# Transformer block: relative-position causal attention followed by a gated feed-forward network

A Trainium2 kernel in raw Bass, and a series of changes to it. Each change is traced through the code, then its result is given.

The kernel runs three stages for four batches of 1024 tokens: normalisation and projections, attention over 16 units of four heads, and `stage3`, which holds the output projection, residual, normalisation and feed-forward network. In `stage3` every engine but GpSimd walks the batches in its own `turn`, preparing batch `n + 1` and finishing batch `n - 1` while the layers of batch `n` run. Each fp32 operand of a feed-forward matmul is split into a high and a low float32r part, and TensorE sums three products per 128-row block into one of four rotating `p_z` banks. ScalarE applies the activation functions, VectorE does the gating, the splits of the hidden values and the statistics, and the sync engine loads `xres` and stores `res`. Semaphore counts with a fixed number per batch (`PRE`, `POST`, `ACTS`, `ZT`) order the engines, and `reader` names the count that frees a `p_z` bank.

## The inputs

The reference program's inputs, by name, type and shape:

~~~text
L0_attn_x: float32 [4, 1024, 128]
L0_attn_Wq: float32 [128, 128]
L0_attn_bq: float32 [128]
L0_attn_Wk: float32 [128, 128]
L0_attn_bk: float32 [128]
L0_attn_Wv: float32 [128, 128]
L0_attn_bv: float32 [128]
L0_attn_Wo: float32 [128, 128]
L0_attn_bo: float32 [128]
L0_attn_rel_key: float32 [256, 8]
L0_ffn_w1_w: float32 [512, 128]
L0_ffn_w1_s: float32 [512]
L0_ffn_w2_w: float32 [512, 128]
L0_ffn_w2_s: float32 [512]
L0_ffn_h1_w: float32 [512, 512]
L0_ffn_h1_s: float32 [512]
L0_ffn_h2_w: float32 [512, 512]
L0_ffn_h2_s: float32 [512]
L0_ffn_w3_w: float32 [128, 512]
L0_ffn_w3_s: float32 [128]
~~~

## The kernel

This version passes the check below. Parts that the changes do not touch are left out, as marked.

~~~python
import concourse.bass as bass
from concourse import mybir
from contextlib import ExitStack
F32 = mybir.dt.float32
F32R = mybir.dt.float32r
BF16 = mybir.dt.bfloat16
ALU = mybir.AluOpType
ACT = mybir.ActivationFunctionType
AX = mybir.AxisListType
B, S, E = 4, 1024, 128
HD, H = 8, 16
P = 256
HID = 512
TOK = B * S
BLK = 128
NB = S // BLK
HG = 4
UNITS = B * H // HG
PARTS = 3
ROWS = PARTS * PARTS * HD
KROWS = 96
EPS = 1e-5
SCALE = float(HD) ** -0.5
MASKED = -1.0e30
GROUPS = [(0,), (1, 7), (2, 6), (3, 5), (4,)]
NG = len(GROUPS)
STEPS = NG * HG
RCH = 16
CHUNKS = 2 * BLK // RCH
HALF = CHUNKS // 2
QB = HG * NB
BG = H // HG
UNIT_QK = PARTS * HD * HG * S
KINDS = 3
BIASCOLS = QB * KINDS * BLK
FC = 512
NC = S // FC
NT = FC // 128
NZ = 4
HC = HID // 128
def is_first(u):
    return isinstance(u, int) and u == 0
def ap(handle, offset, dims):
    return bass.AP(handle, offset, dims)
# ... lines 45 to 55 left out
def build(nc, ctx, x, Wq, bq, Wk, bk, Wv, bv, Wo, bo, rel, w1, s1, w2, s2, h1, sh1, h2, sh2, w3, s3, out):
    def sb(name, shape, dt=F32, where=ctx):
        return where.enter_context(nc.sbuf_tensor(name, shape, dt))
    def ps(name, shape, where=ctx):
        return where.enter_context(nc.psum_tensor(name, shape, F32))
    def sem(name):
        return ctx.enter_context(nc.semaphore(name))
    q_dram = nc.dram_tensor("q_dram", [UNITS, PARTS, HD, HG, S], BF16, kind="Internal")
    k_dram = nc.dram_tensor("k_dram", [UNITS, HD, PARTS, HG, S], BF16, kind="Internal")
    m_dram = nc.dram_tensor("m_dram", [UNITS, PARTS, HG, S], BF16, kind="Internal")
    v_dram = nc.dram_tensor("v_dram", [B, BG, 128, NB, HG, 32], F32, kind="Internal")
    g_dram = nc.dram_tensor("g_dram", [HD, PARTS, P], BF16, kind="Internal")
    gx_dram = nc.dram_tensor("gx_dram", [HD, 2], F32, kind="Internal")
# ... lines 69 to 118 left out
    LNS = 5
    PRT = 14
    with nc.Block() as block:
        @block.sync
        def _(sp):
            for dst, src in ((wq_sb[:, :], Wq), (wk_sb[:, :], Wk), (wv_sb[:, :], Wv),
# ... lines 125 to 128 left out
                             (rel_t[:, :], ap(rel.tensor, 0, [[1, HD], [HD, P]]))):
                sp.dma_start(dst, src).then_inc(s_par, 16)
            sp.dma_start(xin[:, :, :], ap(x.tensor, 0, [[E, 128], [128 * E, NB], [1, E]])).then_inc(s_xin, 16)
            sp.wait_ge(s_gs, 8)
            sp.dma_start(g_dram.ap(), rel_p[:, :, :]).then_inc(s_gst, 16)
# ... lines 134 to 141 left out
            def batch(b, first):
                sp.wait_ge(s_xh, b + 1)
                nxt = (b + 1) % B
                sp.dma_start(xin[:, :, :], ap(x.tensor, nxt * (S * E), [[E, 128], [128 * E, NB], [1, E]])).then_inc(s_xin, 16)
                sp.wait_ge(s_vst, b + 1)
                for g in range(BG):
# ... lines 148 to 169 left out
        def _(pool):
            def step(ins, n):
                ins.then_inc(s_pool, 1)
                pool.wait_ge(s_pool, n)
            step(nc.gpsimd.memset(rel_w[64:KROWS, :], 0.0), 1)
            step(nc.gpsimd.memset(ident[:, :], 0.0), 2)
            step(nc.gpsimd.memset(hmask[:, :], 1.0), 3)
            step(nc.gpsimd.memset(v_st[:, :, :, HD:32], 0.0), 4)
            step(nc.gpsimd.affine_select(out=ident[:, :], in_=ident[:, :], compare_op=ALU.not_equal, fill=1.0,
                                         base=0, pattern=[[-1, 128]], channel_multiplier=1), 5)
            step(nc.gpsimd.affine_select(out=hmask[:, :], in_=hmask[:, :], compare_op=ALU.is_ge, fill=0.0,
                                         base=0, pattern=[[-HD, H]], channel_multiplier=1), 6)
            step(nc.gpsimd.affine_select(out=hmask[:, :], in_=hmask[:, :], compare_op=ALU.is_ge, fill=0.0,
                                         base=HD - 1, pattern=[[HD, H]], channel_multiplier=-1), 7)
            step(nc.gpsimd.memset(v_st[:, :, :, HD:HD + 1], 1.0), 8)
        @block.vector
        def _(dve):
            dve.wait_ge(s_par, 8 * 16)
            nc.vector.tensor_tensor(kb_c[:, :], bk_c[:, :], r0_c[:, :], ALU.add).then_inc(s_gs, 1)
            nc.vector.tensor_scalar(rel_s[:, :], rel_t[:, :], rel_t[:, 0:1], None, ALU.subtract).then_inc(s_gs, 1)
            dve.wait_ge(s_gs, 2)
            nc.vector.tensor_reduce(out=gx[:, 0:1], in_=rel_s[:, :], op=ALU.max, axis=AX.X).then_inc(s_gs, 1)
            nc.vector.tensor_reduce(out=gx[:, 1:2], in_=rel_s[:, :], op=ALU.min, axis=AX.X).then_inc(s_gs, 1)
            nc.vector.tensor_copy(rel_p[:, 0, :], rel_s[:, :]).then_inc(s_gs, 1)
            dve.wait_ge(s_gs, 5)
# ... lines 195 to 201 left out
            def batch(b, first):
                def ln_wait(k):
                    dve.wait_ge(s_ln, b * LNS + k)
# ... lines 205 to 214 left out
                ln_wait(2)
                nc.vector.tensor_scalar(var_e[:, :], mv[:, :, 1], EPS, None, ALU.add).then_inc(s_ln, 1)
                dve.wait_ge(s_std, b + 1)
                nc.vector.reciprocal(rstd[:, :], std[:, :]).then_inc(s_ln, 1)
# ... lines 219 to 228 left out
                dve.wait_ge(s_kf, b + 1)
                nc.vector.tensor_reduce(out=k_ext[:, 0:1], in_=kf[:, :], op=ALU.max, axis=AX.X).then_inc(s_part, 1)
                nc.vector.tensor_reduce(out=k_ext[:, 1:2], in_=kf[:, :], op=ALU.min, axis=AX.X).then_inc(s_part, 1)
                dve.wait_ge(s_qf, b + 1)
                nc.vector.tensor_scalar(q_pos[:, :], qf[:, :], 0.0, None, ALU.max).then_inc(s_part, 1)
                nc.vector.tensor_scalar(q_neg[:, :], qf[:, :], 0.0, None, ALU.min).then_inc(s_part, 1)
                part_wait(2)
                nc.vector.tensor_tensor(k_ext[:, :], k_ext[:, :], g_ext[:, :], ALU.add).then_inc(s_part, 1)
# ... lines 237 to 265 left out
        def _(act):
            act.wait_ge(s_gs, 1)
            act.wait_ge(s_par, 8 * 16)
            def batch(b, first):
                act.wait_ge(s_ln, b * LNS + 3)
                nc.scalar.activation(std[:, :], var_e[:, :], ACT.Sqrt).then_inc(s_std, 1)
                if not first:
                    act.wait_ge(s_v, b)
                for j in range(2):
                    act.wait_ge(s_tr, b * 2 + j + 1)
                    nc.scalar.activation(xT[:, j * 512:(j + 1) * 512], p_tr[:, j * 512:(j + 1) * 512],
                                         ACT.Identity).then_inc(s_xT, 1)
                act.wait_ge(s_q, b + 1)
                if not first:
                    act.wait_ge(s_part, b * PRT)
                nc.scalar.activation(qf[:, :], p_q[:, :], ACT.Identity, bias=bq_c[:, 0:1]).then_inc(s_qf, 1)
                act.wait_ge(s_k, b + 1)
                nc.scalar.activation(kf[:, :], p_k[:, :], ACT.Identity, bias=kb_c[:, 0:1]).then_inc(s_kf, 1)
                if not first:
                    act.wait_ge(s_qst, b * (16 * PARTS * BG))
                if not first:
                    act.wait_ge(s_kst, b * (16 * PARTS * BG))
                act.wait_ge(s_qf, b + 1)
                nc.scalar.activation(q_parts[:, 0, :], qf[:, :], ACT.Identity).then_inc(s_hi, 1)
                act.wait_ge(s_kf, b + 1)
                nc.scalar.activation(k_parts[:, 0, :], kf[:, :], ACT.Identity).then_inc(s_hi, 1)
                act.wait_ge(s_part, b * PRT + 7)
                nc.scalar.activation(q_parts[:, 1, :], q_rest[:, :], ACT.Identity).then_inc(s_hi, 1)
                act.wait_ge(s_part, b * PRT + 8)
                nc.scalar.activation(k_parts[:, 1, :], k_rest[:, :], ACT.Identity).then_inc(s_hi, 1)
                for j in range(2):
                    act.wait_ge(s_u, b * 2 + j + 1)
                    last = nc.scalar.activation(m_neg[:, j * 512:(j + 1) * 512], p_tr[0:H, j * 512:(j + 1) * 512],
                                                ACT.Identity, scale=-1.0)
                    last.then_inc(s_hi, 1)
            turns(act, B, batch)
        @block.tensor
        def _(pe):
            pe.wait_ge(s_par, 8 * 16)
            pe.wait_ge(s_pool, 8)
            def batch(b, first):
                pe.wait_ge(s_xh, b + 1)
                if not first:
                    pe.wait_ge(s_hi, b * 6)
                for t in range(NB):
                    last = nc.tensor.transpose(p_tr[:, t * 128:(t + 1) * 128], xh[:, t, :], ident[:, :])
                    if t % 4 == 3:
                        last.then_inc(s_tr, 1)
                pe.wait_ge(s_xT, b * 2 + 2)
                if not first:
                    pe.wait_ge(s_qf, b)
                for j in range(2):
                    last = nc.tensor.matmul(p_q[:, j * 512:(j + 1) * 512], wq_sb[:, :], xT[:, j * 512:(j + 1) * 512],
                                            start=True, stop=True)
                last.then_inc(s_q, 1)
                if not first:
                    pe.wait_ge(s_kf, b)
                for j in range(2):
                    last = nc.tensor.matmul(p_k[:, j * 512:(j + 1) * 512], wk_sb[:, :], xT[:, j * 512:(j + 1) * 512],
                                            start=True, stop=True)
                last.then_inc(s_k, 1)
                if not first:
                    pe.wait_ge(s_vst, b)
                for t in range(NB):
                    last = nc.tensor.matmul(p_v[:, t * 128:(t + 1) * 128], xT[:, t * 128:(t + 1) * 128], wv_sb[:, :],
                                            start=True, stop=True)
                last.then_inc(s_v, 1)
                pe.wait_ge(s_part, b * PRT + 6)
                for j in range(2):
                    c = slice(j * 512, (j + 1) * 512)
                    nc.tensor.matmul(p_tr[0:H, c], k_sel[:, 0, :], q_pos[:, c], start=True, stop=False)
                    nc.tensor.matmul(p_tr[0:H, c], k_sel[:, 1, :], q_neg[:, c], start=False, stop=True).then_inc(s_u, 1)
            turns(pe, B, batch)
    pone.close()
# ... lines 340 to 370 left out
    ACT_CH = set(range(HALF, HALF + 4))
    NDVE = CHUNKS - len(ACT_CH)
    def dve_count(c):
        return sum(1 for k in range(c + 1) if k not in ACT_CH)
    def act_count(c):
        return sum(1 for k in range(c + 1) if k in ACT_CH)
# ... lines 377 to 394 left out
    with nc.Block() as block:
        @block.sync
        def _(sp):
            def load_qk(u, p):
                sp.dma_start(q_sb[p][0:ROWS, :], ap(q_dram, u * UNIT_QK,
                             [[HG * S, PARTS * HD], [0, PARTS], [1, HG * S]])).then_inc(t_q[p], 16)
                sp.dma_start(q_sb[p][ROWS:ROWS + PARTS, :], ap(m_dram, u * (HG * PARTS * S),
                             [[HG * S, PARTS], [1, HG * S]])).then_inc(t_q[p], 16)
                sp.dma_start(k_sb[p][0:ROWS, :], ap(k_dram, u * UNIT_QK,
                             [[0, PARTS], [HG * S, PARTS * HD], [1, HG * S]])).then_inc(t_k[p], 16)
            def load_v(u, p):
                sp.dma_start(v_sb[p][:, :, :], ap(v_dram, u * (128 * NB * HG * 32),
                             [[NB * HG * 32, 128], [HG * 32, NB], [1, HG * 32]])).then_inc(t_v[p], 16)
            sp.wait_ge(t_ones, 4)
            for p in range(2):
                load_qk(p, p)
                load_v(p, p)
            with sp.Fori(0, UNITS // 2 - 1) as i:
                for p in range(2):
                    sp.wait_ge(t_s, i * (2 * STEPS) + (p + 1) * STEPS)
                    load_qk(i * 2 + p + 2, p)
                    sp.wait_ge(t_pv, i * (2 * NG) + (p + 1) * NG)
                    load_v(i * 2 + p + 2, p)
        @block.gpsimd
        def _(pool):
            for p in range(2):
                nc.gpsimd.memset(q_sb[p][64:KROWS, :], 0.0).then_inc(t_ones, 1)
                pool.wait_ge(t_ones, 2 * p + 1)
                nc.gpsimd.memset(k_sb[p][64:KROWS, :], 1.0).then_inc(t_ones, 1)
                pool.wait_ge(t_ones, 2 * p + 2)
            def masks(n, buf, c):
                r = c * RCH
                wait_alone(pool, t_bev, n[0], t_alone)
                nc.gpsimd.affine_select(out=bias_q(buf, 2, c), in_=bias_q(buf, 0, c), compare_op=ALU.is_ge, fill=0.0,
                                        base=-1 - r, pattern=[[0, QB], [-1, RCH]], channel_multiplier=1).then_inc(t_far, 1)
                wait_alone(pool, t_far, n[1], t_alone)
                nc.gpsimd.affine_select(out=bias_q(buf, 0, c), in_=bias_q(buf, 0, c), compare_op=ALU.is_ge, fill=MASKED,
                                        base=r, pattern=[[0, QB], [1, RCH]], channel_multiplier=-1).then_inc(t_near, 1)
            for c in range(HALF):
                masks((dve_count(c), c + 1), 0, c)
            with pool.Fori(0, UNITS // 2 - 1) as i:
                for p in range(2):
                    for c in range(HALF):
                        masks((i * (2 * NDVE) + (p + 1) * NDVE + dve_count(c), i * (2 * HALF) + (p + 1) * HALF + c + 1),
                              1 - p, c)
            for c in range(HALF):
                masks(((UNITS - 1) * NDVE + dve_count(c), (UNITS - 1) * HALF + c + 1), 1, c)
        @block.tensor
        def _(pe):
# ... lines 444 to 456 left out
            def relative(before, p, c, first=False):
# ... lines 458 to 462 left out
                for k in range(RCH):
                    r = (c % HALF) * RCH + k
                    w0 = P - 1 - r if c < HALF else BLK - 1 - r
                    last = nc.tensor.matmul(bank[:, k * QB:(k + 1) * QB], rel_w[:, w0:w0 + BLK], q[:, r, :],
                                            start=True, stop=True)
                last.then_inc(t_bmm, 1)
            def copies(u_dve, u_act, c):
                if c >= 2:
                    return u_dve + dve_count(c - 2), u_act + act_count(c - 2)
                k = CHUNKS - 2 + c
                return u_dve - NDVE + dve_count(k), u_act - len(ACT_CH) + act_count(k)
            def values(need_exp, p, g, piece):
                pieces = pv_pieces(g)
                if piece >= len(pieces):
                    return
                if piece == 0:
                    pe.wait_ge(t_exp, need_exp)
                j, c, i, end = pieces[piece]
                for h in range(HG):
                    last = nc.tensor.matmul(p_o[32 * h:32 * h + 32, i:end], v_sb[p][:, j, h * 32:(h + 1) * 32],
                                            probs[(p + g) % 2][:, h, c:c + end - i],
                                            start=(j == 0), stop=(j == (3 if end <= 512 else 4)))
                if piece == len(pieces) - 1:
                    last.then_inc(t_pv, 1)
            def unit(u, p, last_unit):
                T0 = u * STEPS
                for s in range(HG, STEPS):
# ... lines 490 to 497 left out
                    if not last_unit:
                        c = s - HG
                        if c == 0:
                            pe.wait_ge(t_q[1 - p], 2 * loads_next(u, p))
                        relative(copies((u + 1) * NDVE, (u + 1) * len(ACT_CH), c), 1 - p, c)
                if last_unit:
                    values(T0 + STEPS, p, NG - 1, 0)
                else:
                    pe.wait_ge(t_k[1 - p], loads_next(u, p))
                    for s in range(HG):
# ... lines 508 to 511 left out
                for n in range(NB):
                    last = nc.tensor.transpose(p_o[:, n * BLK:(n + 1) * BLK], o_raw[:, n * BLK:(n + 1) * BLK], ident[:, :])
                last.then_inc(t_otr, 1)
            turn = [None]
            def loads(u, p):
                return turn[0] * 16 + 16
            def loads_next(u, p):
                return turn[0] * 16 + 16 + 16 * p
            pe.wait_ge(t_q[0], 32)
            for c in range(CHUNKS):
                relative(copies(0, 0, c) if c >= 2 else None, 0, c, first=c < 2)
            pe.wait_ge(t_k[0], 16)
            for s in range(HG):
                scores(s, 0, s, first=s < 2)
            turn[0] = 0
            unit(0, 0, False)
            unit(1, 1, False)
            with pe.Fori(1, UNITS // 2 - 1) as i:
                turn[0] = i
                for p in range(2):
                    unit(i * 2 + p, p, False)
            turn[0] = UNITS // 2 - 1
            unit(UNITS - 2, 0, False)
            unit(UNITS - 1, 1, True)
        @block.vector
        def _(dve):
            def add(T, p, s):
                g, h = divmod(s, HG)
                dve.wait_ge(t_s, T + 1)
                for j, col, n in tile_cols(g):
                    nb = min(KINDS, n)
                    start = h * (NB * KINDS * BLK) + j * (KINDS * BLK)
                    term = bias[p][:, start:start + nb * 512].rearrange("p (k x) -> p k x", x=512)[:, :, 0:BLK]
                    cols = p_s[s % 2][:, col:col + nb * BLK].rearrange("p (k x) -> p k x", x=BLK)
                    last = nc.vector.tensor_tensor(cols, cols, term, ALU.add)
                last.then_inc(t_add, 1)
            def copy_bank(n, buf, c):
                dve.wait_ge(t_bmm, n)
                nc.vector.tensor_copy(bias_q(buf, 0 if c < HALF else 1, c),
                                      p_b[c % 2][:, :].rearrange("p (r q) -> p q r", q=QB)).then_inc(t_bev, 1)
            def ready(u):
                dve.wait_ge(t_near, u * HALF + HALF)
                dve.wait_ge(t_bev, u * NDVE + NDVE)
                dve.wait_ge(t_beva, u * len(ACT_CH) + len(ACT_CH))
            def unit(u, p, last_unit):
                for s in range(HG, STEPS):
# ... lines 558 to 579 left out
            unit(1, 1, False)
            with dve.Fori(1, UNITS // 2 - 1) as i:
                for p in range(2):
                    unit(i * 2 + p, p, False)
            unit(UNITS - 2, 0, False)
            unit(UNITS - 1, 1, True)
        @block.scalar
        def _(act):
            def exps(u, p, s):
# ... lines 589 to 591 left out
                nc.scalar.activation(probs[(p + g) % 2][:, h, 0:width], p_s[s % 2][:, 0:width], ACT.Exp,
                                     scale=SCALE).then_inc(t_exp, 1)
            def copy_bank(n, buf, c):
                act.wait_ge(t_bmm, n)
# ... lines 596 to 622 left out
            unit(1, 1, False)
            with act.Fori(1, UNITS // 2 - 1) as i:
                for p in range(2):
                    unit(i * 2 + p, p, False)
            unit(UNITS - 2, 0, False)
            unit(UNITS - 1, 1, True)
    ptwo.close()
    two.close()
    stage3(nc, ctx, sb, ps, sem, ident, o_all, x, Wo, bo, w1, s1, w2, s2, h1, sh1, h2, sh2, w3, s3, out)
def stage3(nc, ctx, sb, ps, sem, ident, o_all, x, Wo, bo, w1, s1, w2, s2, h1, sh1, h2, sh2, w3, s3, out):
    wo_sb = sb("wo_sb", [128, 128])
    bo_b = sb("bo_b", [128, NC * NT, 128])
    s1_c, s2_c, sh1_c, sh2_c = (sb(n, [128, HC]) for n in ("s1_c", "s2_c", "sh1_c", "sh2_c"))
    s3_c = sb("s3_c", [128, 1])
    WEIGHTS = [("w1", w1, HC, E), ("w2", w2, HC, E), ("h1", h1, HC, HID), ("h2", h2, HC, HID), ("w3", w3, 1, HID)]
    whi = [sb(f"{n}_hi", [128, cols // 128, rows * 128], F32R) for n, _, rows, cols in WEIGHTS]
    wlo = [sb(f"{n}_lo", [128, cols // 128, rows * 128], F32R) for n, _, rows, cols in WEIGHTS]
    x1_all = sb("x1_all", [128, TOK])
    x1T_hi = sb("x1T_hi", [128, S], F32R)
    x1T_lo = sb("x1T_lo", [128, S], F32R)
    act_f = [sb(f"act_f{k}", [128, HC, FC]) for k in range(NC)]
    xres = sb("xres", [128, NB, 128])
    o_cur = sb("o_cur", [128, NB, 128])
    oT = sb("oT", [128, S])
    y = sb("y", [128, NB, 128])
    zT = sb("zT", [128, S])
    res = sb("res", [128, NB, 128])
    st3, st4 = (sb(n, [128, NB, 6]) for n in ("st3", "st4"))
    mv3, mv4 = (sb(n, [128, NB, 2]) for n in ("mv3", "mv4"))
    ve3, sd3, rs3, nm3, ve4, sd4, rs4 = (sb(n, [128, NB]) for n in ("ve3", "sd3", "rs3", "nm3", "ve4", "sd4", "rs4"))
    nat = ExitStack()
    wnat = [sb(f"{n}_nat", [128, rows, cols], F32, nat) for n, _, rows, cols in WEIGHTS]
    nat.close()
    hid_hi = [[sb(f"hid{k}_{l}_hi", [128, HC, FC], F32R) for l in range(2)] for k in range(NC)]
    hid_lo = [[sb(f"hid{k}_{l}_lo", [128, HC, FC], F32R) for l in range(2)] for k in range(NC)]
    p_z = [ps(f"p_z{k}", [128, FC]) for k in range(NZ)]
    p_pre = [ps(f"p_pre{k}", [128, FC]) for k in range(NC)]
    p_post = [ps(f"p_post{k}", [128, FC]) for k in range(NC)]
    a_alone = sem("a_alone")
    a_small = sem("a_small")
    a_wl = [sem(f"a_wl{n}") for n in range(len(WEIGHTS))]
    a_w = sem("a_w")
    a_whi, a_wlo = sem("a_whi"), sem("a_wlo")
    r_x = sem("r_x")
    r_oc = sem("r_oc")
    r_otr, r_oT = sem("r_otr"), sem("r_oT")
    r_y = sem("r_y")
    r_dv = sem("r_dv")
    r_sd = sem("r_sd")
    r_xtr, r_hi, r_lo = sem("r_xtr"), sem("r_hi"), sem("r_lo")
    f_z = sem("f_z")
    f_act = sem("f_act")
    f_mul = sem("f_mul")
    f_hi, f_lo = sem("f_hi"), sem("f_lo")
    w_zT, w_tr, w_dv, w_sd, w_out = sem("w_zT"), sem("w_tr"), sem("w_dv"), sem("w_sd"), sem("w_out")
    PRE, POST = 15, 6
    ACTS = 3 * HC * NC
    ZT = NC * (2 * HC + 2 * HC + 1)
    TILES = [(0, k, w, o) for k in range(NC) for o in range(HC) for w in range(2)]
    TILES += [(l, k, l + 1, o) for l in (1, 2) for k in range(NC) for o in range(HC)]
    TILES += [(3, k, 4, 0) for k in range(NC)]
    assert len(TILES) == ZT
    def split_of(l, k, o):
        return (l * NC + k) * HC + o
    def reader(idx):
        l, k, w, o = TILES[idx]
        if l == 3:
            return w_zT, NC, k
        if l == 0 and w == 1:
            return f_mul, NC * HC, k * HC + o
        return f_act, ACTS, split_of(l, k, o)
    wbanks = [(w, k, rows) for w, (_, _, rows, cols) in enumerate(WEIGHTS) for k in range(cols // 128)]
    with nc.Block() as block:
        @block.sync
        def _(sp):
            def weight(n):
                sp.dma_start(wnat[n][:, :, :], WEIGHTS[n][1].rearrange("(r p) c -> p r c", p=128)).then_inc(a_wl[n], 16)
            weight(0)
            weight(1)
            for dst, src in [(wo_sb[:, :], Wo), (bo_b[:, :, :], ap(bo.tensor, 0, [[0, 128], [0, NB], [1, 128]])),
                             (s3_c[:, :], s3.rearrange("(p a) -> p a", a=1))] + \
                    [(d[:, :], ap(v.tensor, 0, [[1, 128], [128, HC]]))
                     for d, v in ((s1_c, s1), (s2_c, s2), (sh1_c, sh1), (sh2_c, sh2))]:
                sp.dma_start(dst, src).then_inc(a_small, 16)
            def tokens(n):
                sp.dma_start(xres[:, :, :], ap(x.tensor, n * (S * E), [[E, 128], [128 * E, NB], [1, E]])).then_inc(r_x, 16)
            def store(n):
                sp.wait_ge(w_dv, n * POST + POST)
                sp.dma_start(ap(out.tensor, n * (S * E), [[E, 128], [128 * E, NB], [1, E]]),
                             res[:, :, :]).then_inc(w_out, 16)
            tokens(0)
            for n in range(2, len(WEIGHTS)):
                weight(n)
            sp.wait_ge(r_dv, 9)
            tokens(1)
            def turn(n):
                sp.wait_ge(r_dv, n * PRE + 9)
                tokens(n + 1)
                store(n - 1)
            with sp.Fori(1, B - 1) as n:
                turn(n)
            store(B - 2)
            store(B - 1)
            sp.wait_ge(w_out, 16 * B)
        @block.gpsimd
        def _(pool):
            def gather(n, first):
                if not first:
                    pool.wait_ge(r_otr, n * NC)
                src = o_all[:, bass.ds(n * (NB * 128), NB * 128)].rearrange("p (g n d) -> p n g d", g=BG, n=NB)
                nc.gpsimd.tensor_copy(o_cur[:, :, :].rearrange("p n (g d) -> p n g d", g=BG), src).then_inc(r_oc, 1)
            turns(pool, B, gather)
        @block.tensor
        def _(pe):
            def weight_bank(i):
                w, k, rows = wbanks[i]
                if k == 0:
                    pe.wait_ge(a_wl[w], 16)
                if i >= NZ:
                    pe.wait_ge(a_whi, i - NZ + 1)
                    pe.wait_ge(a_wlo, i - NZ + 1)
                for r in range(rows):
                    last = nc.tensor.transpose(p_z[i % NZ][:, r * 128:(r + 1) * 128],
                                               wnat[w][:, r, k * 128:(k + 1) * 128], ident[:, :])
                last.then_inc(a_w, 1)
            def transposes(dst, src, t0):
                for t in range(NT):
                    last = nc.tensor.transpose(dst[:, t * 128:(t + 1) * 128], src(t0 + t), ident[:, :])
                return last
            def pre_outputs(n, first):
                pe.wait_ge(r_oc, n + 1)
                if not first:
                    pe.wait_ge(r_lo, n * NC)
                for k in range(NC):
                    transposes(p_pre[k], lambda t: o_cur[:, t, :], k * NT).then_inc(r_otr, 1)
            def pre_project(n):
                for k in range(NC):
                    pe.wait_ge(r_oT, n * NC + k + 1)
                    for t in range(NT):
                        c = (k * NT + t) * 128
                        last = nc.tensor.matmul(p_pre[k][:, t * 128:(t + 1) * 128], oT[:, c:c + 128], wo_sb[:, :],
                                                start=True, stop=True)
                    last.then_inc(r_y, 1)
            def pre_hidden(n):
                pe.wait_ge(r_dv, n * PRE + PRE)
                for k in range(NC):
                    transposes(p_pre[k], lambda t: y[:, t, :], k * NT).then_inc(r_xtr, 1)
            def post_transpose(n, first):
                for k in range(NC):
                    pe.wait_ge(w_zT, n * NC + k + 1)
                    if k == 0 and not first:
                        pe.wait_ge(w_dv, n * POST)
                    transposes(p_post[k], lambda t: zT[:, t * 128:(t + 1) * 128], k * NT).then_inc(w_tr, 1)
            def layer(n, l, k, first):
                if l == 0:
                    if k == 0:
                        pe.wait_ge(r_lo, n * NC + NC)
                    hi, lo = [x1T_hi[:, k * FC:(k + 1) * FC]], [x1T_lo[:, k * FC:(k + 1) * FC]]
                else:
                    pe.wait_ge(f_lo, n * ACTS + split_of(l - 1, k, HC - 1) + 1)
                    hi, lo = ([t[k][(l + 1) % 2][:, j, :] for j in range(HC)] for t in (hid_hi, hid_lo))
                for idx, (tl, tk, w, o) in enumerate(TILES):
                    if (tl, tk) != (l, k):
                        continue
                    if idx >= NZ:
                        s, per, place = reader(idx - NZ)
                        pe.wait_ge(s, n * per + place + 1)
                    elif not first:
                        s, per, place = reader(max(i for i in range(ZT) if i % NZ == idx))
                        pe.wait_ge(s, n * per + place + 1 - per)
                    bank = p_z[idx % NZ]
                    cols = slice(o * 128, (o + 1) * 128)
                    for j in range(len(hi)):
                        nc.tensor.matmul(bank[:, :], whi[w][:, j, cols], hi[j], start=(j == 0), stop=False)
                        nc.tensor.matmul(bank[:, :], whi[w][:, j, cols], lo[j], start=False, stop=False)
                        last = nc.tensor.matmul(bank[:, :], wlo[w][:, j, cols], hi[j], start=False,
                                                stop=(j == len(hi) - 1))
                    last.then_inc(f_z, 1)
            pe.wait_ge(a_small, 7 * 16)
            weight_bank(0)
            weight_bank(1)
            pre_outputs(0, True)
            pre_project(0)
            for i in range(2, len(wbanks)):
                weight_bank(i)
            pe.wait_ge(a_wlo, len(wbanks))
            pre_hidden(0)
            def turn(n, first, last):
                if not last:
                    pre_outputs(n + 1, False)
                layer(n, 0, 0, first)
                if not first:
                    post_transpose(n - 1, isinstance(n, int) and n == 1)
                if not last:
                    pre_project(n + 1)
                layer(n, 0, 1, first)
                for l in (1, 2):
                    for k in range(NC):
                        layer(n, l, k, first)
                if not last:
                    pre_hidden(n + 1)
                for k in range(NC):
                    layer(n, 3, k, first)
            turn(0, True, False)
            turn(1, False, False)
            with pe.Fori(2, B - 1) as n:
                turn(n, False, False)
            turn(B - 1, False, True)
            post_transpose(B - 1, False)
        @block.scalar
        def _(act):
            def weight_bank(i):
                w, k, rows = wbanks[i]
                act.wait_ge(a_w, i + 1)
                nc.scalar.activation(whi[w][:, k, :], p_z[i % NZ][:, 0:rows * 128], ACT.Copy).then_inc(a_whi, 1)
            def pre_oT(n, first):
                if not first:
                    act.wait_ge(r_y, n * NC)
                for k in range(NC):
                    act.wait_ge(r_otr, n * NC + k + 1)
                    nc.scalar.activation(oT[:, k * FC:(k + 1) * FC], p_pre[k][:, :], ACT.Copy).then_inc(r_oT, 1)
            def pre_root(n, which):
                act.wait_ge(r_dv, n * PRE + (5, 12)[which])
                nc.scalar.activation(sd3[:, :], ve3[:, :], ACT.Sqrt).then_inc(r_sd, 1)
            def pre_hi(n, first):
                if not first:
                    act.wait_ge(f_z, (n - 1) * ZT + 2 * HC * NC)
                for k in range(NC):
                    act.wait_ge(r_xtr, n * NC + k + 1)
                    nc.scalar.activation(x1T_hi[:, k * FC:(k + 1) * FC], p_pre[k][:, :], ACT.Copy).then_inc(r_hi, 1)
            def activations(n, l, k, first):
                fn, sc = ((ACT.Silu, s1_c), (ACT.Gelu, sh1_c), (ACT.Gelu, sh2_c))[l]
                if l == 0 and not first:
                    act.wait_ge(f_lo, n * ACTS + split_of(2, k, HC - 1) + 1 - ACTS)
                for idx, (tl, tk, w, o) in enumerate(TILES):
                    if (tl, tk) == (l, k) and not (l == 0 and w == 1):
                        act.wait_ge(f_z, n * ZT + idx + 1)
                        nc.scalar.activation(act_f[k][:, o, :], p_z[idx % NZ][:, :], fn,
                                             scale=sc[:, o:o + 1]).then_inc(f_act, 1)
            def outputs(n, first):
                if not first:
                    act.wait_ge(w_tr, n * NC)
                for k in range(NC):
                    idx = ZT - NC + k
                    act.wait_ge(f_z, n * ZT + idx + 1)
                    nc.scalar.activation(zT[:, k * FC:(k + 1) * FC], p_z[idx % NZ][:, :], ACT.Copy,
                                         scale=s3_c[:, 0:1]).then_inc(w_zT, 1)
            def post_root(n):
                act.wait_ge(w_dv, n * POST + 3)
                nc.scalar.activation(sd4[:, :], ve4[:, :], ACT.Sqrt).then_inc(w_sd, 1)
            act.wait_ge(a_small, 7 * 16)
            weight_bank(0)
            weight_bank(1)
            pre_oT(0, True)
            pre_root(0, 0)
            for i in range(2, 6):
                weight_bank(i)
            pre_root(0, 1)
            for i in range(6, len(wbanks)):
                weight_bank(i)
            pre_hi(0, True)
            def turn(n, first, last):
                activations(n, 0, 0, first)
                if not last:
                    pre_oT(n + 1, False)
                activations(n, 0, 1, first)
                if not last:
                    pre_root(n + 1, 0)
                if not first:
                    post_root(n - 1)
                activations(n, 1, 0, first)
                activations(n, 1, 1, first)
                if not last:
                    pre_root(n + 1, 1)
                activations(n, 2, 0, first)
                activations(n, 2, 1, first)
                if not last:
                    pre_hi(n + 1, False)
                outputs(n, first)
            turn(0, True, False)
            with act.Fori(1, B - 1) as n:
                turn(n, False, False)
            turn(B - 1, False, True)
            post_root(B - 1)
        @block.vector
        def _(dve):
            def weight_bank(i):
                w, k, rows = wbanks[i]
                dve.wait_ge(a_whi, i + 1)
                nc.vector.tensor_tensor(wlo[w][:, k, :], p_z[i % NZ][:, 0:rows * 128],
                                        whi[w][:, k, :].bitcast(F32), ALU.subtract).then_inc(a_wlo, 1)
            def statistics(st, mv, ve, src, chain, base, k):
                for t in range(NB):
                    last = nc.vector.bn_stats(st[:, t, :], src(t))
                last.then_inc(chain, 1)
                wait_alone(dve, chain, base + k, a_alone)
# ... lines 919 to 921 left out
                dve.wait_ge(chain, base + k + 1)
                nc.vector.tensor_scalar(ve[:, :], mv[:, :, 1], EPS, None, ALU.add).then_inc(chain, 1)
            def pre_step(ins, n, k):
                ins.then_inc(r_dv, 1)
# ... lines 926 to 930 left out
            def x1_rows(n):
                return x1_all[:, bass.ds(n * S, S)].rearrange("p (t e) -> p t e", e=E)
            def pre_y(n, first):
                if not first:
# ... lines 935 to 958 left out
            def pre_lo(n):
                for k in range(NC):
                    c = slice(k * FC, (k + 1) * FC)
                    dve.wait_ge(r_hi, n * NC + k + 1)
                    nc.vector.tensor_tensor(x1T_lo[:, c], p_pre[k][:, :], x1T_hi[:, c].bitcast(F32),
                                            ALU.subtract).then_inc(r_lo, 1)
            def post_statistics(n):
                for k in range(NC):
                    dve.wait_ge(w_tr, n * NC + k + 1)
                statistics(st4, mv4, ve4, lambda t: p_post[t // NT][:, (t % NT) * 128:(t % NT + 1) * 128],
                           w_dv, n * POST, 1)
            def post_out(n, first):
                dve.wait_ge(w_sd, n + 1)
                nc.vector.reciprocal(rs4[:, :], sd4[:, :]).then_inc(w_dv, 1)
                dve.wait_ge(w_dv, n * POST + 4)
                if not first:
                    dve.wait_ge(w_out, n * 16)
                for t in range(NB):
                    last = nc.vector.tensor_scalar(res[:, t, :], p_post[t // NT][:, (t % NT) * 128:(t % NT + 1) * 128],
                                                   mv4[:, t, 0:1], rs4[:, t:t + 1], ALU.subtract, ALU.mult)
                last.then_inc(w_dv, 1)
                dve.wait_ge(w_dv, n * POST + 5)
                nc.vector.tensor_tensor(res[:, :, :], res[:, :, :], x1_rows(n), ALU.add).then_inc(w_dv, 1)
            def split(n, l, k, o):
                src, place = act_f[k][:, o, :], split_of(l, k, o)
                nc.vector.tensor_copy(hid_hi[k][l % 2][:, o, :], src).then_inc(f_hi, 1)
                dve.wait_ge(f_hi, n * ACTS + place + 1)
                nc.vector.tensor_tensor(hid_lo[k][l % 2][:, o, :], src, hid_hi[k][l % 2][:, o, :].bitcast(F32),
                                        ALU.subtract).then_inc(f_lo, 1)
            def gated(n, k):
                for o in range(HC):
                    idx = TILES.index((0, k, 1, o))
                    dve.wait_ge(f_z, n * ZT + idx + 1)
                    dve.wait_ge(f_act, n * ACTS + split_of(0, k, o) + 1)
                    nc.vector.scalar_tensor_tensor(out=act_f[k][:, o, :], in0=p_z[idx % NZ][:, :],
                                                   scalar=s2_c[:, o:o + 1], in1=act_f[k][:, o, :],
                                                   op0=ALU.mult, op1=ALU.mult).then_inc(f_mul, 1)
                    dve.wait_ge(f_mul, n * (NC * HC) + k * HC + o + 1)
                    split(n, 0, k, o)
            def splits(n, l, k):
                for o in range(HC):
                    dve.wait_ge(f_act, n * ACTS + split_of(l, k, o) + 1)
                    split(n, l, k, o)
            dve.wait_ge(a_small, 7 * 16)
            weight_bank(0)
            weight_bank(1)
            pre_y(0, True)
            pre_x1(0)
            for i in range(2, 6):
                weight_bank(i)
            pre_xh(0)
            for i in range(6, len(wbanks)):
                weight_bank(i)
            pre_lo(0)
            def turn(n, first, last):
                gated(n, 0)
                if not last:
                    pre_y(n + 1, False)
                gated(n, 1)
                if not first:
                    post_statistics(n - 1)
                splits(n, 1, 0)
                if not last:
                    pre_x1(n + 1)
                if not first:
                    post_out(n - 1, isinstance(n, int) and n == 1)
                splits(n, 1, 1)
                splits(n, 2, 0)
                if not last:
                    pre_xh(n + 1)
                splits(n, 2, 1)
                if not last:
                    pre_lo(n + 1)
            turn(0, True, False)
            turn(1, False, False)
            with dve.Fori(2, B - 1) as n:
                turn(n, False, False)
            turn(B - 1, False, True)
            post_statistics(B - 1)
            post_out(B - 1, False)
_INS = ['L0_attn_x', 'L0_attn_Wq', 'L0_attn_bq', 'L0_attn_Wk', 'L0_attn_bk', 'L0_attn_Wv', 'L0_attn_bv', 'L0_attn_Wo',
        'L0_attn_bo', 'L0_attn_rel_key', 'L0_ffn_w1_w', 'L0_ffn_w1_s', 'L0_ffn_w2_w', 'L0_ffn_w2_s', 'L0_ffn_h1_w',
        'L0_ffn_h1_s', 'L0_ffn_h2_w', 'L0_ffn_h2_s', 'L0_ffn_w3_w', 'L0_ffn_w3_s']
def kernel(**inputs):
    import numpy as _np
    import concourse.bacc as _bacc
    from concourse import mybir as _mybir
    from concourse.bass_utils import run_bass_kernel_spmd as _run
    nc = _bacc.Bacc("TRN2", target_bir_lowering=False, num_devices=1)
    arrays, args = {}, []
    for name in _INS:
        a = _np.ascontiguousarray(inputs[name])
        arrays[f"in_{name}_dram"] = a
        args.append(nc.dram_tensor(f"in_{name}_dram", a.shape, _mybir.dt.from_np(a.dtype), kind="ExternalInput").ap())
    args.append(nc.dram_tensor("out_dram", (B, S, E), _mybir.dt.float32, kind="ExternalOutput").ap())
    attention_ffn(nc, *args)
    r = _run(nc, [arrays], core_ids=[0])
    return r.results[0]["out_dram"]
~~~

## The check

Each version is built for the chip and then run in the instruction-level simulator with its race detector on. The run must end, and the outputs must be finite and agree with the reference within bounds. A version can fail by a data race (a PSUM bank conflict among them), a semaphore race, a deadlock, NaN or inf, wrong values, a read of memory that it has not written, or a refusal by the build. The simulator fills memory that was never written with NaN and refuses most reads of bytes that still belong to an earlier tile.

## Change 1, to the kernel above

~~~diff
--- before.py
+++ after.py
@@ -663,6 +663,8 @@
     a_wl = [sem(f"a_wl{n}") for n in range(len(WEIGHTS))]
     a_w = sem("a_w")
     a_whi, a_wlo = sem("a_whi"), sem("a_wlo")
+    a_low = sem("a_low")
+    a_sum = sem("a_sum")
     r_x = sem("r_x")
     r_oc = sem("r_oc")
     r_otr, r_oT = sem("r_otr"), sem("r_oT")
@@ -674,6 +676,7 @@
     f_act = sem("f_act")
     f_mul = sem("f_mul")
     f_hi, f_lo = sem("f_hi"), sem("f_lo")
+    f_ghi = sem("f_ghi")
     w_zT, w_tr, w_dv, w_sd, w_out = sem("w_zT"), sem("w_tr"), sem("w_dv"), sem("w_sd"), sem("w_out")
     PRE, POST = 15, 6
     ACTS = 3 * HC * NC
@@ -716,9 +719,9 @@
             sp.wait_ge(r_dv, 9)
             tokens(1)
             def turn(n):
+                store(n - 1)
                 sp.wait_ge(r_dv, n * PRE + 9)
                 tokens(n + 1)
-                store(n - 1)
             with sp.Fori(1, B - 1) as n:
                 turn(n)
             store(B - 2)
~~~

The change moves `store(n - 1)` ahead of the `r_dv` wait and `tokens(n + 1)` in the sync engine's `turn`, and declares three semaphores that nothing uses. Two things are to be checked: whether `w_dv` can reach the count that `store(n - 1)` awaits without the load that `tokens(n + 1)` issues, and whether each reload of `xres` still follows the last read of its previous contents.

In iteration n = 1 `store(0)` awaits `w_dv` at 6. `post_root(0)` awaits the third count, and `post_out(0)` makes the fourth, fifth and sixth. VectorE's `turn(1)` places `post_out(0)` behind `pre_y(2)` and `pre_x1(2)`. Those two hold the first twelve `r_dv` steps of batch 2: ScalarE's `pre_root(n + 1, 1)` awaits the twelfth and precedes `activations(n, 2, 0, first)`, whose result `splits(n, 2, 0)` needs before VectorE reaches `pre_xh(n + 1)`. A batch's reads of `xres` end by its ninth step, because `n * PRE + 9` is the count that permits a reload.

So VectorE needs batch 2's rows before `post_out(0)`, and `tokens(2)` loads them. `tokens(2)` now stands behind `store(0)`, `store(0)` needs `post_out(0)`, that follows `pre_x1(2)`, and its rows need `tokens(2)`. `w_dv` stays below 6 and the circle is closed.

The reload itself keeps its guard: `sp.wait_ge(r_dv, n * PRE + 9)` still stands directly before `tokens(n + 1)`. That order is kept, but the wait is never reached.

Verdict: it deadlocks.

Result: the version deadlocked.

~~~text
DeadlockException: Deadlock detected!
simulate(): machine quiescent with 15 timeline(s) still parked — deadlock:
  Core 0: SP waits for DVE, DVE waits for SP.
  The program has branches, so an instruction said to be still to come may never run.
  Core 0: SP is stuck at I-7898 (FusedRegOps, just before kernel.py:714): w_dv (Sem177) is 3 and must be >= 6. DVE I-7294 (Recipr
~~~

## Change 2, to the kernel above

~~~diff
--- before.py
+++ after.py
@@ -649,6 +649,9 @@
     res = sb("res", [128, NB, 128])
     st3, st4 = (sb(n, [128, NB, 6]) for n in ("st3", "st4"))
     mv3, mv4 = (sb(n, [128, NB, 2]) for n in ("mv3", "mv4"))
+    low_max = sb("low_max", [128, len(WEIGHTS)])
+    low_any = sb("low_any", [128, 1])
+    low_flag = sb("low_flag", [1, 1], mybir.dt.int32)
     ve3, sd3, rs3, nm3, ve4, sd4, rs4 = (sb(n, [128, NB]) for n in ("ve3", "sd3", "rs3", "nm3", "ve4", "sd4", "rs4"))
     nat = ExitStack()
     wnat = [sb(f"{n}_nat", [128, rows, cols], F32, nat) for n, _, rows, cols in WEIGHTS]
@@ -663,6 +666,8 @@
     a_wl = [sem(f"a_wl{n}") for n in range(len(WEIGHTS))]
     a_w = sem("a_w")
     a_whi, a_wlo = sem("a_whi"), sem("a_wlo")
+    a_low = sem("a_low")
+    a_sum = sem("a_sum")
     r_x = sem("r_x")
     r_oc = sem("r_oc")
     r_otr, r_oT = sem("r_otr"), sem("r_oT")
@@ -690,7 +695,9 @@
             return w_zT, NC, k
         if l == 0 and w == 1:
             return f_mul, NC * HC, k * HC + o
-        return f_act, ACTS, split_of(l, k, o)
+        if l == 0:
+            return f_act, ACTS, split_of(l, k, o)
+        return f_hi, ACTS, split_of(l, k, o)
     wbanks = [(w, k, rows) for w, (_, _, rows, cols) in enumerate(WEIGHTS) for k in range(cols // 128)]
     with nc.Block() as block:
         @block.sync
@@ -773,7 +780,7 @@
                     if k == 0 and not first:
                         pe.wait_ge(w_dv, n * POST)
                     transposes(p_post[k], lambda t: zT[:, t * 128:(t + 1) * 128], k * NT).then_inc(w_tr, 1)
-            def layer(n, l, k, first):
+            def layer(n, l, k, first, low_parts):
                 if l == 0:
                     if k == 0:
                         pe.wait_ge(r_lo, n * NC + NC)
@@ -794,8 +801,9 @@
                     cols = slice(o * 128, (o + 1) * 128)
                     for j in range(len(hi)):
                         nc.tensor.matmul(bank[:, :], whi[w][:, j, cols], hi[j], start=(j == 0), stop=False)
-                        nc.tensor.matmul(bank[:, :], whi[w][:, j, cols], lo[j], start=False, stop=False)
-                        last = nc.tensor.matmul(bank[:, :], wlo[w][:, j, cols], hi[j], start=False,
+                        if low_parts:
+                            nc.tensor.matmul(bank[:, :], wlo[w][:, j, cols], hi[j], start=False, stop=False)
+                        last = nc.tensor.matmul(bank[:, :], whi[w][:, j, cols], lo[j], start=False,
                                                 stop=(j == len(hi) - 1))
                     last.then_inc(f_z, 1)
             pe.wait_ge(a_small, 7 * 16)
@@ -807,27 +815,38 @@
                 weight_bank(i)
             pe.wait_ge(a_wlo, len(wbanks))
             pre_hidden(0)
-            def turn(n, first, last):
+            def turn(n, first, last, low_parts):
+                def layer_of(l, k):
+                    layer(n, l, k, first, low_parts)
                 if not last:
                     pre_outputs(n + 1, False)
-                layer(n, 0, 0, first)
+                layer_of(0, 0)
                 if not first:
                     post_transpose(n - 1, isinstance(n, int) and n == 1)
                 if not last:
                     pre_project(n + 1)
-                layer(n, 0, 1, first)
+                layer_of(0, 1)
                 for l in (1, 2):
                     for k in range(NC):
-                        layer(n, l, k, first)
+                        layer_of(l, k)
                 if not last:
                     pre_hidden(n + 1)
                 for k in range(NC):
-                    layer(n, 3, k, first)
-            turn(0, True, False)
-            turn(1, False, False)
-            with pe.Fori(2, B - 1) as n:
-                turn(n, False, False)
-            turn(B - 1, False, True)
+                    layer_of(3, k)
+            def batches(low_parts):
+                turn(0, True, False, low_parts)
+                turn(1, False, False, low_parts)
+                with pe.Fori(2, B - 1) as n:
+                    turn(n, False, False, low_parts)
+                turn(B - 1, False, True, low_parts)
+            pe.wait_ge(a_low, 3)
+            nc.tensor.matmul(p_post[0][0:1, 0:128], low_any[:, :], ident[:, :], start=True, stop=True).then_inc(a_sum, 1)
+            pe.wait_ge(a_low, 4)
+            low = pe.value_load(low_flag[0:1, 0:1], min_val=0, max_val=1)
+            with pe.If(low > 0):
+                batches(True)
+            with pe.If(low < 1):
+                batches(False)
             post_transpose(B - 1, False)
         @block.scalar
         def _(act):
@@ -859,6 +878,9 @@
                         act.wait_ge(f_z, n * ZT + idx + 1)
                         nc.scalar.activation(act_f[k][:, o, :], p_z[idx % NZ][:, :], fn,
                                              scale=sc[:, o:o + 1]).then_inc(f_act, 1)
+                        if l > 0:
+                            nc.scalar.activation(hid_hi[k][l % 2][:, o, :], p_z[idx % NZ][:, :], fn,
+                                                 scale=sc[:, o:o + 1]).then_inc(f_hi, 1)
             def outputs(n, first):
                 if not first:
                     act.wait_ge(w_tr, n * NC)
@@ -981,7 +1003,8 @@
                 nc.vector.tensor_tensor(res[:, :, :], res[:, :, :], x1_rows(n), ALU.add).then_inc(w_dv, 1)
             def split(n, l, k, o):
                 src, place = act_f[k][:, o, :], split_of(l, k, o)
-                nc.vector.tensor_copy(hid_hi[k][l % 2][:, o, :], src).then_inc(f_hi, 1)
+                if l == 0:
+                    nc.vector.tensor_copy(hid_hi[k][l % 2][:, o, :], src).then_inc(f_hi, 1)
                 dve.wait_ge(f_hi, n * ACTS + place + 1)
                 nc.vector.tensor_tensor(hid_lo[k][l % 2][:, o, :], src, hid_hi[k][l % 2][:, o, :].bitcast(F32),
                                         ALU.subtract).then_inc(f_lo, 1)
@@ -1010,6 +1033,17 @@
             for i in range(6, len(wbanks)):
                 weight_bank(i)
             pre_lo(0)
+            dve.wait_ge(a_wlo, len(wbanks))
+            for w in range(len(WEIGHTS)):
+                last = nc.vector.tensor_reduce(out=low_max[:, w:w + 1], in_=wlo[w][:, :, :].bitcast(F32), op=ALU.max,
+                                               axis=AX.XY, apply_absolute_value=True)
+            last.then_inc(a_low, 1)
+            dve.wait_ge(a_low, 1)
+            nc.vector.tensor_scalar(low_max[:, :], low_max[:, :], 0.0, None, ALU.is_gt).then_inc(a_low, 1)
+            dve.wait_ge(a_low, 2)
+            nc.vector.tensor_reduce(out=low_any[:, :], in_=low_max[:, :], op=ALU.max, axis=AX.X).then_inc(a_low, 1)
+            dve.wait_ge(a_sum, 1)
+            nc.vector.tensor_reduce(out=low_flag[:, :], in_=p_post[0][0:1, 0:128], op=ALU.max, axis=AX.X).then_inc(a_low, 1)
             def turn(n, first, last):
                 gated(n, 0)
                 if not last:
~~~

The change lets ScalarE write `hid_hi` for the later layers, counted on `f_hi`, and skips the `wlo` matmuls when a runtime flag finds them all zero. Two things are to be checked: whether each `f_hi` count identifies one write although ScalarE and VectorE both increment it, and whether the `a_low`/`a_sum` handshake delivers a finished 0-or-1 `low_flag` before `value_load` reads it.

In batch 0 VectorE's copies for `l == 0` are meant as `f_hi` counts 1 to 8, and ScalarE's new writes as 9 to 24. ScalarE's first one awaits `f_z` at 17, tile (1, 0, 2, 0). TensorE issues that tile after `f_lo` at 4, `f_act` at 7 from `reader(12)`, and, one tile earlier, `f_mul` at 6 from `reader(11)`. The sixth `f_mul` comes from the `scalar_tensor_tensor` for k = 1, o = 1, which precedes that pair's `tensor_copy` into `hid_hi`.

Waits for 1 to 5 lie before that instruction on VectorE. The wait for 6 lies after it, and nothing orders ScalarE's increment behind it. With `f_hi` at 5, either the copy or ScalarE can make it 6. The subtraction may then read an unfinished `hid_hi`; this is a semaphore race on `f_hi`.

The handshake is sound: `a_low` counts 1 to 3 finish a 0-or-1 `low_any`, the matmul raises `a_sum`, and the fourth `a_low` follows the reduction into `low_flag`, before `value_load`.

Verdict: it fails with a semaphore race.

Result: the version failed with a semaphore race.

~~~text
SemaphoreRace: Activation (I-7576) increments semaphore 172:f_hi from 8 to 9 and is not ordered after DVE (I-8073)'s wait for it >= 6, which can be met by DVE (I-8071) (incremented it to 6) and also by this update: on hardware the wait may pass after either.
~~~

## Change 3, to the kernel above

This one passes the check and is taken as given; later changes start from it.

~~~diff
--- before.py
+++ after.py
@@ -649,6 +649,9 @@
     res = sb("res", [128, NB, 128])
     st3, st4 = (sb(n, [128, NB, 6]) for n in ("st3", "st4"))
     mv3, mv4 = (sb(n, [128, NB, 2]) for n in ("mv3", "mv4"))
+    low_max = sb("low_max", [128, len(WEIGHTS)])
+    low_any = sb("low_any", [128, 1])
+    low_flag = sb("low_flag", [1, 1], mybir.dt.int32)
     ve3, sd3, rs3, nm3, ve4, sd4, rs4 = (sb(n, [128, NB]) for n in ("ve3", "sd3", "rs3", "nm3", "ve4", "sd4", "rs4"))
     nat = ExitStack()
     wnat = [sb(f"{n}_nat", [128, rows, cols], F32, nat) for n, _, rows, cols in WEIGHTS]
~~~

## Change 4, on top of change 3

~~~diff
--- before.py
+++ after.py
@@ -666,6 +666,8 @@
     a_wl = [sem(f"a_wl{n}") for n in range(len(WEIGHTS))]
     a_w = sem("a_w")
     a_whi, a_wlo = sem("a_whi"), sem("a_wlo")
+    a_low = sem("a_low")
+    a_sum = sem("a_sum")
     r_x = sem("r_x")
     r_oc = sem("r_oc")
     r_otr, r_oT = sem("r_otr"), sem("r_oT")
@@ -677,9 +679,11 @@
     f_act = sem("f_act")
     f_mul = sem("f_mul")
     f_hi, f_lo = sem("f_hi"), sem("f_lo")
+    f_ghi = sem("f_ghi")
     w_zT, w_tr, w_dv, w_sd, w_out = sem("w_zT"), sem("w_tr"), sem("w_dv"), sem("w_sd"), sem("w_out")
     PRE, POST = 15, 6
     ACTS = 3 * HC * NC
+    GHI = 2 * HC * NC
     ZT = NC * (2 * HC + 2 * HC + 1)
     TILES = [(0, k, w, o) for k in range(NC) for o in range(HC) for w in range(2)]
     TILES += [(l, k, l + 1, o) for l in (1, 2) for k in range(NC) for o in range(HC)]
@@ -693,7 +697,9 @@
             return w_zT, NC, k
         if l == 0 and w == 1:
             return f_mul, NC * HC, k * HC + o
-        return f_act, ACTS, split_of(l, k, o)
+        if l == 0:
+            return f_act, ACTS, split_of(l, k, o)
+        return f_ghi, GHI, split_of(l, k, o) - NC * HC
     wbanks = [(w, k, rows) for w, (_, _, rows, cols) in enumerate(WEIGHTS) for k in range(cols // 128)]
     with nc.Block() as block:
         @block.sync
@@ -776,7 +782,7 @@
                     if k == 0 and not first:
                         pe.wait_ge(w_dv, n * POST)
                     transposes(p_post[k], lambda t: zT[:, t * 128:(t + 1) * 128], k * NT).then_inc(w_tr, 1)
-            def layer(n, l, k, first):
+            def layer(n, l, k, first, low_parts):
                 if l == 0:
                     if k == 0:
                         pe.wait_ge(r_lo, n * NC + NC)
@@ -797,8 +803,9 @@
                     cols = slice(o * 128, (o + 1) * 128)
                     for j in range(len(hi)):
                         nc.tensor.matmul(bank[:, :], whi[w][:, j, cols], hi[j], start=(j == 0), stop=False)
-                        nc.tensor.matmul(bank[:, :], whi[w][:, j, cols], lo[j], start=False, stop=False)
-                        last = nc.tensor.matmul(bank[:, :], wlo[w][:, j, cols], hi[j], start=False,
+                        if low_parts:
+                            nc.tensor.matmul(bank[:, :], wlo[w][:, j, cols], hi[j], start=False, stop=False)
+                        last = nc.tensor.matmul(bank[:, :], whi[w][:, j, cols], lo[j], start=False,
                                                 stop=(j == len(hi) - 1))
                     last.then_inc(f_z, 1)
             pe.wait_ge(a_small, 7 * 16)
@@ -810,27 +817,38 @@
                 weight_bank(i)
             pe.wait_ge(a_wlo, len(wbanks))
             pre_hidden(0)
-            def turn(n, first, last):
+            def turn(n, first, last, low_parts):
+                def layer_of(l, k):
+                    layer(n, l, k, first, low_parts)
                 if not last:
                     pre_outputs(n + 1, False)
-                layer(n, 0, 0, first)
+                layer_of(0, 0)
                 if not first:
                     post_transpose(n - 1, isinstance(n, int) and n == 1)
                 if not last:
                     pre_project(n + 1)
-                layer(n, 0, 1, first)
+                layer_of(0, 1)
                 for l in (1, 2):
                     for k in range(NC):
-                        layer(n, l, k, first)
+                        layer_of(l, k)
                 if not last:
                     pre_hidden(n + 1)
                 for k in range(NC):
-                    layer(n, 3, k, first)
-            turn(0, True, False)
-            turn(1, False, False)
-            with pe.Fori(2, B - 1) as n:
-                turn(n, False, False)
-            turn(B - 1, False, True)
+                    layer_of(3, k)
+            def batches(low_parts):
+                turn(0, True, False, low_parts)
+                turn(1, False, False, low_parts)
+                with pe.Fori(2, B - 1) as n:
+                    turn(n, False, False, low_parts)
+                turn(B - 1, False, True, low_parts)
+            pe.wait_ge(a_low, 3)
+            nc.tensor.matmul(p_post[0][0:1, 0:128], low_any[:, :], ident[:, :], start=True, stop=True).then_inc(a_sum, 1)
+            pe.wait_ge(a_low, 4)
+            low = pe.value_load(low_flag[0:1, 0:1], min_val=0, max_val=1)
+            with pe.If(low > 0):
+                batches(True)
+            with pe.If(low < 1):
+                batches(False)
             post_transpose(B - 1, False)
         @block.scalar
         def _(act):
@@ -984,8 +1002,11 @@
                 nc.vector.tensor_tensor(res[:, :, :], res[:, :, :], x1_rows(n), ALU.add).then_inc(w_dv, 1)
             def split(n, l, k, o):
                 src, place = act_f[k][:, o, :], split_of(l, k, o)
-                nc.vector.tensor_copy(hid_hi[k][l % 2][:, o, :], src).then_inc(f_hi, 1)
-                dve.wait_ge(f_hi, n * ACTS + place + 1)
+                if l == 0:
+                    nc.vector.tensor_copy(hid_hi[k][l % 2][:, o, :], src).then_inc(f_hi, 1)
+                    dve.wait_ge(f_hi, n * (NC * HC) + place + 1)
+                else:
+                    dve.wait_ge(f_ghi, n * GHI + place - NC * HC + 1)
                 nc.vector.tensor_tensor(hid_lo[k][l % 2][:, o, :], src, hid_hi[k][l % 2][:, o, :].bitcast(F32),
                                         ALU.subtract).then_inc(f_lo, 1)
             def gated(n, k):
@@ -1013,6 +1034,17 @@
             for i in range(6, len(wbanks)):
                 weight_bank(i)
             pre_lo(0)
+            dve.wait_ge(a_wlo, len(wbanks))
+            for w in range(len(WEIGHTS)):
+                last = nc.vector.tensor_reduce(out=low_max[:, w:w + 1], in_=wlo[w][:, :, :].bitcast(F32), op=ALU.max,
+                                               axis=AX.XY, apply_absolute_value=True)
+            last.then_inc(a_low, 1)
+            dve.wait_ge(a_low, 1)
+            nc.vector.tensor_scalar(low_max[:, :], low_max[:, :], 0.0, None, ALU.is_gt).then_inc(a_low, 1)
+            dve.wait_ge(a_low, 2)
+            nc.vector.tensor_reduce(out=low_any[:, :], in_=low_max[:, :], op=ALU.max, axis=AX.X).then_inc(a_low, 1)
+            dve.wait_ge(a_sum, 1)
+            nc.vector.tensor_reduce(out=low_flag[:, :], in_=p_post[0][0:1, 0:128], op=ALU.max, axis=AX.X).then_inc(a_low, 1)
             def turn(n, first, last):
                 gated(n, 0)
                 if not last:
~~~

The change drops VectorE's copies into `hid_hi` for the later layers, makes `split` and `reader` use `f_ghi` there, and skips the `wlo` matmuls when a flag computed by VectorE and TensorE is zero. Two things are to be checked: whether the rebased `f_hi` and `f_ghi` counts in `split` and `reader` match the increments in every batch, and whether the `a_low`/`a_sum` handshake completes and leaves `low_flag` valid before `value_load`.

For `l == 0` the copies raise `f_hi` 8 times a batch, and the wait `n * (NC * HC) + place + 1` fits that. `f_ghi` is created by this change, so only its lines can raise it. They hold two uses: `reader` returns it for `l` 1 and 2, and `split` awaits it. No `then_inc` on it is added; ScalarE's `activations` still raises only `f_act`. `f_ghi` stays at 0.

In batch 0 `splits(0, 1, 0)` passes `f_act` at 9 and then awaits `f_ghi` at 0 + 8 - 8 + 1 = 1, so VectorE stops. TensorE computes tiles 16 to 19, and for tile 20 asks `reader(16)`, which gives place 8 - 8 = 0 and again `f_ghi` at 1. Both branches of the `If` contain this wait. `f_z` stops at 20, and ScalarE's `activations(0, 1, 1, True)` awaits 21. The engines are parked for good.

The handshake completes earlier: `a_low` reaches 3, the matmul raises `a_sum`, and the fourth count precedes `value_load`. A second fault lies behind the wait: `split` no longer writes `hid_hi` for `l > 0`, yet its subtraction reads it.

Verdict: it deadlocks.

Result: the version deadlocked.

~~~text
DeadlockException: Deadlock detected!
simulate(): machine quiescent with 53 timeline(s) still parked — deadlock:
  core 0 I-6609: parked on DeviceAcquire { device: Engine { engine: PE, component: WAIT_STAGE }, role: OTHER, parts: DeviceParts { mask: 65535, mode: 0 } }
  core 0 I-6609: parked on SemWait { wait: SyncWait { sync_type: semaphore, id: 174, ant_name: Some("f_ghi"), wait_mode: sem_ge_imm, wait_value: Some(1), wait_reg: None }, receive_overhead_ns: 29 }
  core 0 I-6610: parked on DeviceAcquire { device: Engine { engine: PE, component: WAIT_STAGE }, role: OTHER, parts: DeviceParts { mask: 65535, mode: 0 } }
  core 0 I-6611: parked on DeviceAcquire { device: Engine { engine: PE, component: WAIT_STAGE }, role: OTHER, parts: DeviceParts { mask: 65535, mode: 0 } }
[cut]
~~~
